# A change to a kernel

A Trainium2 kernel in Tile for eight cores. Each change is traced through the code before it is run; then its result is given, and at the end why.

## The inputs

From the reference program:

~~~python
kernel_name = 'mk_decoder_preln_d1_seqx_r4_2f26c4'
~~~

The reference program's inputs, by name, type and shape, before any split over the cores:

~~~text
x: bfloat16 [1, 2048, 256]
ctx_1024: bfloat16 [1, 1601, 256]
L0_attn_W_qkv: bfloat16 [256, 768]
L0_attn_b_qkv: bfloat16 [768]
L0_attn_ln_w: bfloat16 [256]
L0_attn_ln_b: bfloat16 [256]
L0_xattn_Wq: bfloat16 [256, 256]
L0_xattn_bq: bfloat16 [256]
L0_xattn_Wk: bfloat16 [256, 256]
L0_xattn_bk: bfloat16 [256]
L0_xattn_Wv: bfloat16 [256, 256]
L0_xattn_bv: bfloat16 [256]
L0_xattn_Wo: bfloat16 [256, 256]
L0_xattn_bo: bfloat16 [256]
L0_ffn_Wq: bfloat16 [256, 256]
L0_ffn_bq: bfloat16 [256]
L0_ffn_Wk: bfloat16 [256, 256]
L0_ffn_bk: bfloat16 [256]
L0_ffn_Wv: bfloat16 [256, 256]
L0_ffn_bv: bfloat16 [256]
L0_ffn_Wo: bfloat16 [256, 256]
L0_ffn_bo: bfloat16 [256]
L0_ffn_router_w: bfloat16 [256, 1]
L0_ffn_router_b: bfloat16 [1]
L0_ffn_W1: bfloat16 [4, 256, 1024]
L0_ffn_b1: bfloat16 [4, 1024]
L0_ffn_W2: bfloat16 [4, 1024, 256]
L0_ffn_b2: bfloat16 [4, 256]
L0_ffn_ln1_g: bfloat16 [256]
L0_ffn_ln1_b: bfloat16 [256]
L0_ffn_ln2_g: bfloat16 [256]
L0_ffn_ln2_b: bfloat16 [256]
~~~

## The kernel

This version passes the check below. Lines that stand in the diff are not repeated here, as marked.

~~~python
from contextlib import ExitStack
import ml_dtypes
import numpy as np
import concourse.bass as bass
from concourse import mybir
BF = mybir.dt.bfloat16
F32 = mybir.dt.float32
I32 = mybir.dt.int32
A = mybir.AluOpType
AF = mybir.ActivationFunctionType
ET = mybir.EngineType
GROUP = [list(range(8))]
EPS = 1e-5
KTX = 13
# ... lines 15 to 47 stand in the diff
    w = {k: v[tuple(slice(None) for _ in v.shape)] for k, v in ins.items()}
    V, S, G, T = nc.vector, nc.scalar, nc.gpsimd, nc.tensor
    def const_bf(name, arr):
        return nc.inline_tensor(np.ascontiguousarray(arr.astype(ml_dtypes.bfloat16)), name=name)
# ... lines 52 to 63 stand in the diff
        ptp = es.enter_context(tc.sbuf_pool(name="ptp", bufs=3))
        pss = es.enter_context(tc.psum_pool(name="pss", bufs=2))
        psm = es.enter_context(tc.psum_pool(name="psm", bufs=1))
        psa = es.enter_context(tc.psum_pool(name="psa", bufs=1))
        es.enter_context(tc.manual_schedule(engines={ET.PE, ET.Activation}))
        def C(name, shape, dt=BF):
            return cst.tile(shape, dt, name=name)
        def big(dt=F32):
            return pss.tile([128, 3, 512 if dt == F32 else 1024], dt, name="s")
        def misc(shape=(128, 512), dt=F32):
            return psm.tile(list(shape), dt, name="m")
        alt = [0]
        def early(shape=(128, 512), dt=F32):
# ... lines 77 to 108 stand in the diff
            nc.gpsimd.dma_start(
# ... lines 110 to 115 stand in the diff
        bc = {}
# ... lines 117 to 125 stand in the diff
        for i, n in enumerate(["Wq", "Wk", "Wv", "Wo"]):
            loadw(nc.sync, Wf[:, i], "L0_ffn_" + n)
# ... lines 128 to 155 stand in the diff
        wfk = C("wfk", [128, 2, 512])
        V.memset(wxq[:], 0.0)
        V.memset(wxk[:], 0.0)
        Vx = C("Vx", [128, KTX, 16, 17])
        V.memset(Vx[:, 0:12, :, 16:17], 1.0)
        V.memset(Vx[:, 12], 0.0)
# ... lines 162 to 180 stand in the diff
            mv = wk.tile([128, 2], F32, name="mv" + nm)
            V.bn_aggr(mv[:], st[:])
            ve = wk.tile([128, 1], F32, name="ve" + nm)
            if extra_var is None:
                V.tensor_scalar_add(ve[:], mv[:, 1:2], EPS)
            else:
                V.scalar_tensor_tensor(ve[:], extra_var, EPS, mv[:, 1:2], A.mult, A.add)
            rs = wk.tile([128, 1], F32, name="rs" + nm)
            powr(rs[:], ve[:], 1, mhalf)
            return mv[:, 0:1], rs[:]
        def layernorm(xin, dst, nm):
            m, r = stats(xin, nm)
            V.tensor_scalar(dst, xin, m, r, A.subtract, A.mult)
        def affine_ln(xin, dst, nm, gamma, resid, extra_var=None):
            m, r = stats(xin, nm, extra_var)
            tmp = wk.tile([128, 256], F32, name="aln")
            V.scalar_tensor_tensor(tmp[:], xin, m, gamma, A.subtract, A.mult)
            V.scalar_tensor_tensor(dst, tmp[:], r, resid, A.mult, A.add)
        def transpose2(src, dst, copy=None):
            p = misc((128, 2, 128), BF)
# ... lines 201 to 248 stand in the diff
            for c in range(2):
                for t in range(n):
                    T.transpose(p[:, c, t * 128 : t * 128 + 128], ctx[:, g0 + t, c * 128 : c * 128 + 128], ident[:])
            copy(cT[:, :, g0 * 128 : (g0 + n) * 128], p[:])
        KTx = C("KTx", [128, 4, 1664])
        def kx_fill(g, k0, n, alloc, on_act):
            p = alloc()
            for c in range(2):
                T.matmul(p[:, 0:n], wxk[:, c, g * 128 : g * 128 + 128], cT[:, c, k0 : k0 + n], start=c == 0, stop=c == 1)
            bias = bcol[:, 68 + g : 69 + g]
            if on_act:
                S.activation(KTx[:, g, k0 : k0 + n], p[:, 0:n], AF.Identity, bias=bias)
            else:
                V.tensor_scalar(KTx[:, g, k0 : k0 + n], p[:, 0:n], bias, None, A.add)
        def vx_fill(k, n, alloc, copy):
            p = alloc()
            for i in range(n):
# ... lines 266 to 325 stand in the diff
        x1 = C("x1", [128, 2, 256], F32)
        hT = C("hT", [128, 2, 2, 128])
        QTx = C("QTx", [128, 4, 256])
        QTf = C("QTf", [128, 4, 256])
        def q_fill(src, wq, bcols, dst, t, act_some=False):
            p = misc()
            for g in range(4):
                for c in range(2):
                    T.matmul(p[:, g * 128 : g * 128 + 128], wq[:, c, g * 128 : g * 128 + 128], src[:, c], start=c == 0, stop=c == 1)
            for g in range(4):
                d, s_, b_ = dst[:, g, t * 128 : t * 128 + 128], p[:, g * 128 : g * 128 + 128], bcol[:, bcols + g : bcols + g + 1]
                if act_some and g % 2:
# ... lines 338 to 364 stand in the diff
        def out_bias(Wo, bcols, i):
            p = misc()
            for c in range(2):
                T.matmul(p[0:1, 0:256], bvc[:, bcols + c : bcols + c + 1], Wo[:, c], start=c == 0, stop=False)
            T.matmul(p[0:1, 0:256], onesc[0:1], bo[:, i], start=False, stop=True)
            V.tensor_copy(ob[0:1, i], p[0:1, 0:256])
            V.tensor_tensor(ob[32:33, i], p[0:1, 0:256], ob[0:1, i], A.subtract)
        x2 = C("x2", [128, 2, 256], F32)
        src = C("src", [128, 2, 256], F32)
        srcT = C("srcT", [128, 2, 2, 128])
        ev = C("ev", [128, 2, 8, 256])
# ... lines 376 to 401 stand in the diff
            for g in range(4):
                for c in range(2):
                    T.matmul(p[:, g * 128 : g * 128 + 128], wxk[:, c, g * 128 : g * 128 + 128], cT[:, c, 1536:1664], start=c == 0, stop=c == 1)
            for g in range(4):
                V.tensor_scalar(KTx[:, g, 1536:1664], p[:, g * 128 : g * 128 + 128], bcol[:, 68 + g : 69 + g], None, A.add)
            yield
            p = misc()
            for c in range(2):
# ... lines 410 to 418 stand in the diff
            yield 5
# ... lines 420 to 436 stand in the diff
            V.reciprocal(rec[:], a3[:, :, 16:17])
            an = wk.tile([128, 256], BF, name="an")
            V.tensor_tensor(an[:].rearrange("p (h d) -> p h d", d=16), a3[:, :, 0:16], rec[:].to_broadcast([128, 16, 16]), A.mult)
            return an
        def out_proj(aT, Wo, i):
            p = misc()
            for c in range(2):
                T.matmul(p[:, 0:256], aT[:, c], Wo[:, c], start=c == 0, stop=False)
            T.matmul(p[:, 0:256], ones2[:], ob[:, i], start=False, stop=True)
            return p[:, 0:256]
        def cross_tail(t, an):
            yield 1
            aT = wk.tile([128, 2, 128], BF, name="aT")
            transpose2(an, aT[:])
            yield 1
            p = out_proj(aT, woT, 0)
            V.tensor_tensor(x2[:, t], p, x1[:, t], A.add)
            m, r = stats(x2[:, t], "2")
            sb = wk.tile([128, 256], BF, name="sb")
            V.tensor_scalar(sb[:], x2[:, t], m, r, A.subtract, A.mult)
            yield 2
            transpose2(sb, srcT[:, t])
            exchange(ev[:, t], srcT[:, t].rearrange("p c q -> p (c q)"))
# ... lines 460 to 465 stand in the diff
                for g in range(4):
                    p = misc()
                    for c in range(2):
                        T.matmul(p[:], wfk[:, c, g * 128 : g * 128 + 128], e4[:, q4 * 4 : q4 * 4 + 4, c], start=c == 0, stop=c == 1)
                    o = t * 1024 + q4 * 512
                    V.tensor_scalar(KTf[:, g, o : o + 512], p[:], bcol[:, 76 + g : 77 + g], None, A.add)
                    yield
                for r in range(q4 * 4, q4 * 4 + 4, 2):
                    p = misc()
                    for i in range(2):
                        for c in range(2):
# ... lines 477 to 483 stand in the diff
            yield 1
            aT = wk.tile([128, 2, 128], BF, name="aT")
            transpose2(an, aT[:])
            yield 1
            p = out_proj(aT, Wf[:, 3], 1)
            z = wk.tile([128, 256], F32, name="z")
            V.tensor_tensor(z[:], p, src[:, t], A.add)
            y = wk.tile([128, 256], F32, name="y")
            affine_ln(z[:], y[:], "3", bc["L0_ffn_ln1_g"][:], bc["L0_ffn_ln1_b"][:])
            yb = wk.tile([128, 256], BF, name="yb")
            V.tensor_copy(yb[:], y[:])
            yield 3
            yT = wk.tile([128, 2, 128], BF, name="yT")
            transpose2(yb, yT[:])
            ky = wk.tile([128, 1], F32, name="ky")
            yy = wk.tile([128, 256], F32, name="yy")
            V.scalar_tensor_tensor(yy[:], y[:], 1.0, rw[:], A.mult, A.mult, accum_out=ky[:])
            V.tensor_tensor(ky[:], ky[:], rb[:], A.add)
            ki = wk.tile([128, 1], I32, name="ki")
            V.tensor_copy(ki[:], ky[:])
            kf = wk.tile([128, 1], F32, name="kf")
            V.tensor_copy(kf[:], ki[:])
            gt = wk.tile([128, 1], F32, name="gt")
            V.tensor_tensor(gt[:], kf[:], ky[:], A.is_gt)
            V.tensor_tensor(kf[:], kf[:], gt[:], A.subtract)
            V.tensor_copy(ki[:], kf[:])
            V.tensor_single_scalar(ki[:], ki[:], 3, A.bitwise_and)
            V.tensor_copy(kf[:], ki[:])
            mk = wk.tile([128, 4], F32, name="mk")
            for e in range(4):
                V.tensor_single_scalar(mk[:, e : e + 1], kf[:], float(e), A.is_equal)
            yield 1
            hF = wk.tile([128, 4, 8, 128], BF, name="hF", tag="x8")
            nb = 3 if last else 1
            items = [(e, f) for e in range(4) for f in range(8)]
            for i0 in range(0, 32, 4 * nb):
                chunk = items[i0 : i0 + 4 * nb]
                pt = big() if last else misc()
                for i, (e, f) in enumerate(chunk):
                    dst = (pt[:, i // 4] if last else pt)[:, (i % 4) * 128 : (i % 4) * 128 + 128]
                    for c in range(2):
                        T.matmul(dst, W1[:, e, c, f * 128 : f * 128 + 128], yT[:, c], start=c == 0, stop=c == 1)
                for i, (e, f) in enumerate(chunk):
                    dst = (pt[:, i // 4] if last else pt)[:, (i % 4) * 128 : (i % 4) * 128 + 128]
                    bias = bcol[:, e * 8 + f : e * 8 + f + 1]
                    if last and i % 2:
                        S.activation(hF[:, e, f], dst, AF.Relu, bias=bias)
                    else:
                        V.tensor_scalar(hF[:, e, f], dst, bias, 0.0, A.add, A.max)
# ... lines 533 to 541 stand in the diff
            V.tensor_tensor(x2b[:], x2[:, t], bc["L0_ffn_ln2_b"][:], A.add)
            o = wk.tile([128, 256], BF, name="o")
            affine_ln(y[:], o[:], "4", bc["L0_ffn_ln2_g"][:], x2b[:])
# ... lines 545 to 599 stand in the diff
        bg.drain()
~~~

## The check

Each version is built for the chip and then run in the instruction-level simulator with its race detector on. The run must end, and the outputs must be finite and agree with the reference within bounds. A version can fail by a data race, a semaphore race, a deadlock, NaN or inf, wrong values, a read of memory that it has not written, or a refusal by the build. The simulator fills memory that was never written with NaN and refuses most reads of bytes that still belong to an earlier tile. Tile gives a tile its slot at its first write; tiles of one tag take their slots in the order in which the code first writes them, while other ready work may be reordered; a deadlock over slots is found when the kernel is built.

## Change 1, to the kernel above

~~~diff
--- before.py
+++ after.py
@@ -15,33 +15,31 @@
 def input_shard_spec():
     return {}
 class Background:
+    HOLD = -1
     def __init__(self):
         self.tasks = []
         self.now = 0
+        self.held = None
     def add(self, gen):
         self.tasks.append([gen, self.now])
-    def step(self, cap):
-        done = 0
-        progress = True
-        while done < cap and progress:
-            progress = False
-            for t in list(self.tasks):
-                if done >= cap:
-                    break
-                if t[1] > self.now:
-                    continue
+    def one(self, force=False):
+        for t in [self.held] if self.held else list(self.tasks):
+            while force or t[1] <= self.now:
                 try:
                     d = next(t[0])
-                    t[1] = self.now + (d or 0)
-                    done += 1
-                    progress = True
                 except StopIteration:
                     self.tasks.remove(t)
-                    progress = True
+                    break
+                self.held = t if d == self.HOLD else None
+                t[1] = self.now + max(d or 0, 0)
+                return True
+        return False
+    def tick(self):
         self.now += 1
     def drain(self):
         while self.tasks:
-            self.step(100)
+            if not self.one():
+                self.tick()
 def kernel(tc, ins, outs):
     nc = tc.nc
     out = outs[0][:, :, :]
@@ -52,12 +50,10 @@
     ident_d = const_bf("c_ident", np.eye(128, dtype=np.float32))
     pp, cc_ = np.arange(128)[:, None], np.arange(192)[None]
     mB = ((cc_ - pp >= 0) & (cc_ - pp < 64)) / 128.0
-    mA = np.zeros((128, 64))
-    mA[:64] = ((np.arange(64)[None] - np.arange(64)[:, None] + 64) < 64) / 128.0
-    mask_d = const_bf("c_mask", np.concatenate([mA, mB, mB[:, :128]], 1))
-    flag = np.zeros((8, 128), np.float32)
-    flag[1:, :64] = 1
-    flag_d = nc.inline_tensor(flag, name="c_flag")
+    mask_d = const_bf("c_mask", mB)
+    mA = np.zeros((8, 64, 64))
+    mA[1:] = ((np.arange(64)[None] - np.arange(64)[:, None] + 64) < 64) / 128.0
+    maskh_d = const_bf("c_maskh", mA.reshape(512, 64))
     with ExitStack() as es:
         cst = es.enter_context(tc.sbuf_pool(name="cst", bufs=1))
         wk = es.enter_context(tc.sbuf_pool(name="wk", bufs=2))
@@ -77,32 +73,28 @@
             alt[0] ^= 1
             return psm.tile(list(shape), dt, name="m") if alt[0] else psa.tile(list(shape), dt, name="acc")
         pid = nc.sync.partition_id()
-        pida = nc.scalar.partition_id()
-        xo = C("xo", [128, 2, 256])
-        xh = C("xh", [128, 256])
-        V.memset(xh[64:128], 0.0)
-        nc.sync.dma_start(out=xo[:], in_=w["x"][0, bass.ds(pid * 256, 256), :].rearrange("(t p) c -> p t c", p=128))
+        zz = C("zz", [128, 512])
+        V.memset(zz[:], 0.0)
         ident = C("ident", [128, 128])
-        nc.gpsimd.dma_start(out=ident[:], in_=ident_d[:])
-        nc.scalar.dma_start(out=xh[0:64], in_=w["x"][0, bass.ds((pida * 256 + 1984) % 2048, 64), :])
+        nc.scalar.dma_start(out=ident[:], in_=ident_d[:])
         Wqkv = C("Wqkv", [128, 2, 768])
         nc.scalar.dma_start(out=Wqkv[:], in_=w["L0_attn_W_qkv"].rearrange("(c p) o -> p c o", p=128))
-        hflag = C("hflag", [128, 1], F32)
-        nc.sync.dma_start(out=hflag[:], in_=flag_d[bass.ds(pid, 1), :].rearrange("o p -> p o"))
-        waug = C("waug", [128, 768])
-        V.memset(waug[:], 0.0)
-        nc.sync.dma_start(out=waug[1:2], in_=w["L0_attn_b_qkv"].rearrange("(o c) -> o c", o=1))
-        mask = C("mask", [128, 384])
-        nc.scalar.dma_start(out=mask[:], in_=mask_d[:])
+        xo = C("xo", [128, 2, 256])
+        xh = C("xh", [64, 256])
+        nc.sync.dma_start(out=xo[:], in_=w["x"][0, bass.ds(pid * 256, 256), :].rearrange("(t p) c -> p t c", p=128))
+        nc.sync.dma_start(out=xh[:], in_=w["x"][0, bass.ds((pid * 256 + 1984) % 2048, 64), :])
+        maskh = C("maskh", [64, 64])
+        nc.sync.dma_start(out=maskh[:], in_=maskh_d[bass.ds(pid * 64, 64), :])
         Wx = C("Wx", [128, 4, 2, 256])
         def loadw(eng, dst, n):
             eng.dma_start(out=dst, in_=w[n].rearrange("(c p) o -> p c o", p=128))
-        loadw(nc.sync, Wx[:, 0], "L0_xattn_Wq")
+        loadw(nc.scalar, Wx[:, 0], "L0_xattn_Wq")
         loadw(nc.scalar, Wx[:, 1], "L0_xattn_Wk")
+        S.preload_act_table(AF.Exp)
+        waug = C("waug", [2, 768])
+        nc.sync.dma_start(out=waug[1:2], in_=w["L0_attn_b_qkv"].rearrange("(o c) -> o c", o=1))
+        mask = C("mask", [128, 192])
         ctx = wk.tile([128, 13, 256], BF, name="ctx", tag="x8")
-        V.memset(ctx[64:128, 12], 0.0)
-        nc.sync.dma_start(out=ctx[:, 0:4], in_=w["ctx_1024"][0, 0:512, :].rearrange("(t p) c -> p t c", p=128))
-        loadw(nc.scalar, Wx[:, 2], "L0_xattn_Wv")
         brow = C("brow", [128, 128])
         V.memset(brow[:], 0.0)
         for i, n in enumerate(["L0_xattn_bq", "L0_xattn_bk", "L0_ffn_bq", "L0_ffn_bk"]):
@@ -110,6 +102,9 @@
                 out=brow[64 + 4 * i : 68 + 4 * i].rearrange("g (j d) -> g j d", d=32)[:, :, 0:16],
                 in_=w[n].rearrange("(g j d) -> g j d", j=4, d=16),
             )
+        nc.sync.dma_start(out=ctx[:, 0:4], in_=w["ctx_1024"][0, 0:512, :].rearrange("(t p) c -> p t c", p=128))
+        nc.sync.dma_start(out=mask[:], in_=mask_d[:])
+        loadw(nc.sync, Wx[:, 2], "L0_xattn_Wv")
         nc.sync.dma_start(out=brow[0:32], in_=w["L0_ffn_b1"].rearrange("e (f p) -> (e f) p", p=128))
         nc.sync.dma_start(out=brow[32:34], in_=w["L0_xattn_bv"].rearrange("(c p) -> c p", p=128))
         nc.sync.dma_start(out=brow[34:36], in_=w["L0_ffn_bv"].rearrange("(c p) -> c p", p=128))
@@ -117,9 +112,11 @@
         def load_bc(eng, n):
             bc[n] = C("bc_" + n, [128, 256])
             eng.dma_start(out=bc[n][:], in_=w[n].partition_broadcast(128))
-        load_bc(nc.scalar, "L0_attn_ln_w")
-        load_bc(nc.scalar, "L0_attn_ln_b")
-        nc.sync.dma_start(out=ctx[:, 4:12], in_=w["ctx_1024"][0, 512:1536, :].rearrange("(t p) c -> p t c", p=128))
+        load_bc(nc.sync, "L0_attn_ln_b")
+        load_bc(nc.sync, "L0_attn_ln_w")
+        nc.sync.dma_start(out=ctx[:, 4:8], in_=w["ctx_1024"][0, 512:1024, :].rearrange("(t p) c -> p t c", p=128))
+        nc.sync.dma_start(out=ctx[:, 8:12], in_=w["ctx_1024"][0, 1024:1536, :].rearrange("(t p) c -> p t c", p=128))
+        V.memset(ctx[64:128, 12], 0.0)
         nc.sync.dma_start(out=ctx[0:65, 12], in_=w["ctx_1024"][0, 1536:1601, :])
         loadw(nc.sync, Wx[:, 3], "L0_xattn_Wo")
         Wf = C("Wf", [128, 4, 2, 256])
@@ -128,28 +125,25 @@
         bo = C("bo", [1, 2, 256])
         nc.sync.dma_start(out=bo[:, 0], in_=w["L0_xattn_bo"].rearrange("(o c) -> o c", o=1))
         nc.sync.dma_start(out=bo[:, 1], in_=w["L0_ffn_bo"].rearrange("(o c) -> o c", o=1))
-        b2 = C("b2", [128, 4, 256])
-        G.memset(b2[:], 0.0)
+        b2 = C("b2", [1, 4, 256])
         for n in ["L0_ffn_ln1_g", "L0_ffn_ln1_b", "L0_ffn_ln2_g", "L0_ffn_ln2_b"]:
             load_bc(nc.sync, n)
         rw = C("rw", [128, 256])
         nc.sync.dma_start(out=rw[:], in_=w["L0_ffn_router_w"].rearrange("c o -> (c o)").partition_broadcast(128))
         rb = C("rb", [128, 1])
         nc.sync.dma_start(out=rb[:], in_=w["L0_ffn_router_b"].partition_broadcast(128))
-        nc.sync.dma_start(out=b2[0:1], in_=w["L0_ffn_b2"].rearrange("(o e) c -> o e c", o=1))
+        nc.sync.dma_start(out=b2[:], in_=w["L0_ffn_b2"].rearrange("(o e) c -> o e c", o=1))
         W1 = C("W1", [128, 4, 2, 1024])
         W2 = C("W2", [128, 4, 8, 256])
         for e in range(4):
             nc.sync.dma_start(out=W1[:, e], in_=w["L0_ffn_W1"][e].rearrange("(c p) f -> p c f", p=128))
             nc.sync.dma_start(out=W2[:, e], in_=w["L0_ffn_W2"][e].rearrange("(f p) o -> p f o", p=128))
+        onesc = C("onesc", [128, 1])
+        V.memset(onesc[:], 1.0)
         mhalf = C("mhalf", [128, 4], F32)
         G.memset(mhalf[:], -0.5)
         phalf = C("phalf", [128, 4], F32)
         G.memset(phalf[:], 0.5)
-        ms = C("ms", [128, 3, 128])
-        V.memset(ms[:], 0.0)
-        onesc = C("onesc", [128, 1])
-        V.memset(onesc[:], 1.0)
         wxq = C("wxq", [128, 2, 512])
         wxk = C("wxk", [128, 2, 512])
         wfq = C("wfq", [128, 2, 512])
@@ -162,19 +156,14 @@
         V.memset(Vx[0:64, 12, :, 16:17], 1.0)
         V.memset(Vx[64:65, 12, :, 16:17], 1.0)
         Vf = C("Vf", [128, 16, 16, 17])
-        V.memset(Vf[:, :, :, 16:17], 1.0)
         ones2 = C("ones2", [128, 128])
         G.memset(ones2[:], 0.0)
         G.memset(ones2[0:1], 1.0)
         G.memset(ones2[32:33], 1.0)
-        zz = C("zz", [128, 272])
-        G.memset(zz[:], 0.0)
-        G.memset(wfq[:], 0.0)
-        G.memset(wfk[:], 0.0)
         ob = C("ob", [128, 2, 256])
         G.memset(ob[:], 0.0)
         def powr(dst, src, n, half):
-            G.tensor_tensor(dst, src, half[:, 0:n], A.pow)
+            G.tensor_tensor(dst, src, half[0 : dst.shape[0], 0:n], A.pow)
         def stats(xin, nm, extra_var=None):
             st = wk.tile([128, 6], F32, name="st" + nm)
             V.bn_stats(st[:], xin)
@@ -201,48 +190,60 @@
             for c in range(2):
                 T.transpose(p[:, c], src[:, c * 128 : c * 128 + 128], ident[:])
             (copy or V.tensor_copy)(dst, p[:])
-        xT = C("xT", [128, 2, 384])
-        pt0 = big(BF)
+        warm = big()
+        for i in range(9):
+            T.matmul(warm[:, i % 3], zz[:, 0:128], zz[:], start=True, stop=True)
+        pcs = warm
+        for a, b in ((0, 512), (512, 768)):
+            for c in range(2):
+                T.matmul(pcs[0:1, a // 512, 0 : b - a], onesc[:], Wqkv[:, c, a:b], start=c == 0, stop=c == 1)
+        xT = C("xT", [128, 2, 320])
+        ptA = early((128, 2, 192), BF)
         for c in range(2):
             cs = slice(c * 128, c * 128 + 128)
-            T.transpose(pt0[:, 0, c * 256 : c * 256 + 128], xh[:, cs], ident[:])
-            T.transpose(pt0[:, 0, c * 256 + 128 : c * 256 + 256], xo[:, 0, cs], ident[:])
-        S.copy(xT[:, :, 0:256], pt0[:, 0, 0:512].rearrange("p (c t) -> p c t", c=2))
-        for c in range(2):
-            cs = slice(c * 128, c * 128 + 128)
-            T.transpose(pt0[:, 1, c * 128 : c * 128 + 128], xo[:, 1, cs], ident[:])
-        S.copy(xT[:, :, 256:384], pt0[:, 1, 0:256].rearrange("p (c t) -> p c t", c=2))
-        mv0 = C("mv0", [128, 3, 2], F32)
-        st0 = C("st0", [128, 3, 6], F32)
-        for t, s_ in ((1, xo[:, 0]), (0, xh[:]), (2, xo[:, 1])):
-            V.bn_stats(st0[:, t], s_)
-            V.bn_aggr(mv0[:, t], st0[:, t])
-        ve0 = C("ve0", [128, 3], F32)
-        V.tensor_scalar_add(ve0[:], mv0[:, :, 1], EPS)
-        sd0 = C("sd0", [128, 3], F32)
-        powr(sd0[:], ve0[:], 3, phalf)
-        V.tensor_copy(ms[:, :, 0], mv0[:, :, 0])
-        rv0 = C("rv0", [128, 3], F32)
-        V.reciprocal(rv0[:], ve0[:])
-        V.tensor_scalar(rv0[:, 0:1], rv0[:, 0:1], hflag[:], None, A.mult)
-        V.tensor_copy(ms[:, :, 1], sd0[:])
-        pcs = big()
-        for a, b in ((0, 512), (512, 768)):
-            for c in range(2):
-                T.matmul(pcs[0:1, a // 512, 0 : b - a], onesc[:], Wqkv[:, c, a:b], start=c == 0, stop=c == 1)
+            T.transpose(ptA[:, c, 0:64], xh[:, cs], ident[0:64, 0:64])
+            T.transpose(ptA[:, c, 64:192], xo[:, 0, cs], ident[:])
         S.mul(waug[0:1, 0:512], pcs[0:1, 0], -1.0)
         S.mul(waug[0:1, 512:768], pcs[0:1, 1, 0:256], -1.0)
+        for c in range(2):
+            S.copy(xT[:, c, 0:192], ptA[:, c])
+        ptB = early((128, 2, 128), BF)
+        for c in range(2):
+            T.transpose(ptB[:, c], xo[:, 1, c * 128 : c * 128 + 128], ident[:])
+        S.copy(xT[:, :, 192:320], ptB[:])
+        mv0 = C("mv0", [128, 3, 2], F32)
+        V.memset(mv0[:, 0], 1.0)
+        st0 = C("st0", [128, 3, 6], F32)
+        ve0 = C("ve0", [128, 3], F32)
+        sd0 = C("sd0", [128, 3], F32)
+        rv0 = C("rv0", [128, 3], F32)
+        ms = C("ms", [128, 3, 2])
+        aug = C("aug", [2, 320])
+        def row_stats(t, x_, n):
+            V.bn_stats(st0[0:n, t], x_)
+            V.bn_aggr(mv0[0:n, t], st0[0:n, t])
+        def row_std(a, b):
+            V.tensor_scalar_add(ve0[:, a:b], mv0[:, a:b, 1], EPS)
+            powr(sd0[:, a:b], ve0[:, a:b], b - a, phalf)
+            V.tensor_copy(ms[:, a:b, 0], mv0[:, a:b, 0])
+            V.reciprocal(rv0[:, a:b], ve0[:, a:b])
+            V.tensor_copy(ms[:, a:b, 1], sd0[:, a:b])
+        row_stats(1, xo[:, 0], 128)
+        row_stats(0, xh[:], 64)
+        row_std(0, 2)
+        row_stats(2, xo[:, 1], 128)
+        row_std(2, 3)
         woT = C("woT", [128, 2, 256])
         wvT = C("wvT", [128, 2, 256])
-        def transpose_w(i, dst, pad):
-            p = early((128, 2, 256), BF)
+        def transpose_w(i, dst, pad, alloc=early, copy=None):
+            p = alloc((128, 2, 256), BF)
             for ic in range(2):
                 for oc in range(2):
                     T.transpose(p[:, ic, oc * 128 : oc * 128 + 128], Wx[:, i, oc, ic * 128 : ic * 128 + 128], ident[:])
             if pad:
-                S.copy(dst[:].rearrange("p c (h d) -> p c h d", d=32)[:, :, :, 0:16], p[:].rearrange("p c (h d) -> p c h d", d=16))
+                (copy or S.copy)(dst[:].rearrange("p c (h d) -> p c h d", d=32)[:, :, :, 0:16], p[:].rearrange("p c (h d) -> p c h d", d=16))
             else:
-                S.copy(dst[:], p[:])
+                (copy or S.copy)(dst[:], p[:])
         cT = wk.tile([128, 2, 1664], BF, name="cT", tag="x8")
         def transpose_ctx(g0, n, alloc, copy):
             p = alloc((128, 2, n * 128), BF)
@@ -266,60 +267,72 @@
                 for c in range(2):
                     T.matmul(p[:, i * 256 : i * 256 + 256], cT[:, c, (k + i) * 128 : (k + i) * 128 + 128], wvT[:, c], start=c == 0, stop=c == 1)
             copy(Vx[:, k : k + n, :, 0:16], p[:, 0 : n * 256].rearrange("p (k h d) -> p k h d", k=n, d=16))
-        qT = C("qT", [128, 2, 256], F32)
-        kT = C("kT", [128, 2, 384], F32)
+        qT = C("qT", [128, 2, 2, 128], F32)
+        kT = C("kT", [128, 2, 320], F32)
         v0 = C("v0", [128, 3, 256], F32)
-        sT = C("sT", [128, 3, 256], F32)
-        V.memset(sT[:, 0, 64:128], 0.0)
-        V.memset(sT[:, 1, 192:256], 0.0)
+        sT = C("sT", [128, 2, 192], F32)
         pq = big()
-        def qk_mm(step, first, last):
-            for o in range(2):
-                os_ = slice(o * 128, o * 128 + 128)
-                l, r = (Wqkv[:, step, os_], xT[:, step, 128:384]) if step < 2 else (waug[:, os_], aug[:, 128:384])
-                T.matmul(pq[:, 0, o * 256 : o * 256 + 256], l, r, start=first and o == 0, stop=last, skip_group_check=True)
-            for o in range(2):
-                os_ = slice(256 + o * 128, 256 + o * 128 + 128)
-                l, r = (Wqkv[:, step, os_], xT[:, step]) if step < 2 else (waug[:, os_], aug[:])
-                T.matmul(pq[:, 1 + o, 0:384], l, r, start=first, stop=last, skip_group_check=True)
-        qk_mm(0, True, False)
-        qk_mm(1, False, False)
+        pv = big()
+        TOK = ((0, 64), (64, 192), (192, 320))
+        def qk_mm(step, t, first, last):
+            q0, q1 = TOK[1 + t]
+            k0, k1 = (0, 192) if t == 0 else (192, 320)
+            for i, (wof, a, b, bank, off) in enumerate(((0, q0, q1, 2 * t, 0), (256, k0, k1, 1 + t, 256 * t))):
+                n = b - a
+                for o in range(2):
+                    ws = slice(wof + o * 128, wof + o * 128 + 128)
+                    l, r = (Wqkv[:, step, ws], xT[:, step, a:b]) if step < 2 else (waug[:, ws], aug[:, a:b])
+                    st = first and o == 0 and (t == 0 or i == 0)
+                    T.matmul(pq[:, bank, off + o * n : off + o * n + n], l, r, start=st, stop=last, skip_group_check=True)
+        def v_mm(t, steps):
+            a, b = TOK[t]
+            for c in steps:
+                l, r = (xT[:, c, a:b], Wqkv[:, c, 512:768]) if c < 2 else (aug[:, a:b], waug[:, 512:768])
+                T.matmul(pv[0 : b - a, t, 0:256], l, r, start=c == 0, stop=c == 2, skip_group_check=True)
+        qk_mm(0, 0, True, False)
+        qk_mm(1, 0, False, False)
+        v_mm(1, (0, 1))
+        v_mm(0, (0, 1))
+        paug = early((2, 320), BF)
+        for t in (1, 0):
+            n = TOK[t][1] - TOK[t][0]
+            T.transpose(paug[:, slice(*TOK[t])], ms[0:n, t], ident[0:n, 0:n])
+        S.copy(aug[:, 0:192], paug[:, 0:192])
+        qk_mm(0, 1, True, False)
+        qk_mm(1, 1, False, False)
+        v_mm(2, (0, 1))
+        qk_mm(2, 0, False, True)
+        v_mm(1, (2,))
+        v_mm(0, (2,))
+        V.tensor_copy(qT[:, :, 0], pq[:, 0, 0:256].rearrange("p (o q) -> p o q", o=2))
+        S.copy(kT[:, :, 0:192], pq[:, 1, 0:384].rearrange("p (o q) -> p o q", o=2))
+        V.tensor_scalar(v0[:, 1], pv[:, 1, 0:256], rv0[:, 1:2], None, A.mult)
+        V.tensor_scalar(v0[0:64, 0], pv[0:64, 0, 0:256], rv0[0:64, 0:1], None, A.mult)
+        T.transpose(paug[:, 192:320], ms[:, 2], ident[:])
+        S.copy(aug[:, 192:320], paug[:, 192:320])
         transpose_w(0, wxq, True)
+        psc = early()
+        for c in range(2):
+            T.matmul(psc[:, 0:128], kT[:, c, 64:192], qT[:, c, 0], start=c == 0, stop=c == 1)
+        for c in range(2):
+            T.matmul(psc[0:64, 128:192], kT[:, c, 0:64], qT[:, c, 0, 0:64], start=c == 0, stop=c == 1)
+        V.tensor_tensor(sT[:, 0, 0:128], psc[:, 0:128], mask[:, 0:128], A.mult)
+        V.tensor_tensor(sT[0:64, 0, 128:192], psc[0:64, 128:192], maskh[:], A.mult)
+        qk_mm(2, 1, False, True)
+        S.copy(qT[:, :, 1], pq[:, 2, 0:256].rearrange("p (o q) -> p o q", o=2))
+        S.copy(kT[:, :, 192:320], pq[:, 2, 256:512].rearrange("p (o q) -> p o q", o=2))
+        v_mm(2, (2,))
+        po = big()[:, 0, 0:256]
+        T.matmul(po, sT[:, 0, 0:128], v0[:, 1], start=True, stop=False, skip_group_check=True)
+        T.matmul(po[0:64], sT[0:64, 0, 128:192], v0[0:64, 0], start=False, stop=True, skip_group_check=True)
+        S.activation(v0[:, 2], pv[:, 2, 0:256], AF.Copy, scale=rv0[:, 2:3])
         transpose_w(1, wxk, True)
-        for t in range(3):
-            T.transpose(pt0[:, 2, t * 128 : t * 128 + 128], ms[:, t], ident[:])
-        aug = C("aug", [128, 384])
-        S.copy(aug[:], pt0[:, 2, 0:384])
-        qk_mm(2, False, True)
-        V.tensor_copy(qT[:].rearrange("p a b -> p (a b)"), pq[:, 0])
-        S.copy(kT[:], pq[:, 1:3, 0:384])
-        pv = big()
-        for t in range(3):
-            dst = pv[:, t, 0:256]
-            ts = slice(t * 128, t * 128 + 128)
-            for c in range(2):
-                T.matmul(dst, xT[:, c, ts], Wqkv[:, c, 512:768], start=c == 0, stop=False)
-            T.matmul(dst, aug[:, ts], waug[:, 512:768], start=False, stop=True)
-            V.tensor_scalar(v0[:, t], dst, rv0[:, t : t + 1], None, A.mult)
         pb = early((128, 128), BF)
         T.transpose(pb[:], brow[:], ident[:])
         bcol = C("bcol", [128, 128], F32)
         S.copy(bcol[:], pb[:])
         bvc = C("bvc", [128, 4])
         S.copy(bvc[:], pb[:, 32:36])
-        psc = big()
-        for c in range(2):
-            T.matmul(psc[:, 1, 0:192], kT[:, c, 128:256], qT[:, c, 0:192], start=c == 0, stop=c == 1)
-        for c in range(2):
-            T.matmul(psc[:, 0, 0:64], kT[:, c, 0:128], qT[:, c, 0:64], start=c == 0, stop=c == 1)
-        V.tensor_tensor(sT[:, 1, 0:192], psc[:, 1, 0:192], mask[:, 64:256], A.mult)
-        V.tensor_tensor(sT[:, 0, 0:64], psc[:, 0, 0:64], mask[:, 0:64], A.mult)
-        transpose_ctx(0, 4, early, S.copy)
-        po = big()
-        T.matmul(po[:, 0, 0:256], sT[:, 1, 0:128], v0[:, 1], start=True, stop=False)
-        T.matmul(po[:, 0, 0:256], sT[:, 0, 0:128], v0[:, 0], start=False, stop=True)
-        for c in range(2):
-            T.matmul(psc[:, 2, 0:128], kT[:, c, 256:384], qT[:, c, 128:256], start=c == 0, stop=c == 1)
         xb = C("xb", [128, 2, 256], F32)
         for t in range(2):
             G.tensor_tensor(xb[:, t], xo[:, t], bc["L0_attn_ln_b"][:], A.add)
@@ -338,27 +351,20 @@
                     S.activation(d, s_, AF.Identity, bias=b_)
                 else:
                     V.tensor_scalar(d, s_, b_, None, A.add)
-        def stage1_norm(t):
-            affine_ln(po[:, t, 0:256], x1[:, t], "o", bc["L0_attn_ln_w"][:], xb[:, t], extra_var=ve0[:, 1 + t : 2 + t])
-            h = wk.tile([128, 256], BF, name="h")
-            layernorm(x1[:, t], h[:], "1")
-            return h
-        h0 = stage1_norm(0)
-        V.tensor_tensor(sT[:, 2, 0:128], psc[:, 2, 0:128], mask[:, 256:384], A.mult)
+        affine_ln(po, x1[:, 0], "o", bc["L0_attn_ln_w"][:], xb[:, 0], extra_var=ve0[:, 1:2])
+        h0 = wk.tile([128, 256], BF, name="h")
+        layernorm(x1[:, 0], h0[:], "1")
+        transpose_ctx(0, 4, early, S.copy)
+        transpose_w(2, wvT, False)
         for g in range(4):
             kx_fill(g, 0, 512, early, True)
-        transpose_w(2, wvT, False)
-        T.matmul(po[:, 1, 0:256], sT[:, 1, 128:256], v0[:, 1], start=True, stop=False)
-        T.matmul(po[:, 1, 0:256], sT[:, 2, 0:128], v0[:, 2], start=False, stop=True)
         vx_fill(0, 2, early, S.copy)
         vx_fill(2, 2, early, S.copy)
-        transpose_ctx(4, 4, early, S.copy)
-        for g in range(4):
-            kx_fill(g, 512, 512, early, True)
         transpose2(h0, hT[:, 0], S.copy)
         q_fill(hT[:, 0], wxq, 64, QTx, 0, True)
-        po1 = wk.tile([128, 256], F32, name="po1")
-        V.tensor_copy(po1[:], po[:, 1, 0:256])
+        V.memset(wfq[:], 0.0)
+        V.memset(wfk[:], 0.0)
+        V.memset(Vf[:, :, :, 16:17], 1.0)
         for c in range(2):
             G.tensor_copy(wfk[:, c].rearrange("p (h d) -> p h d", d=32)[:, :, 0:16], Wf[:, 1, c].rearrange("p (h d) -> p h d", d=16))
             G.tensor_copy(wfq[:, c].rearrange("p (h d) -> p h d", d=32)[:, :, 0:16], Wf[:, 0, c].rearrange("p (h d) -> p h d", d=16))
@@ -376,26 +382,28 @@
         KTf = C("KTf", [128, 4, 2048])
         eo = C("eo", [128, 2, 8, 256])
         bg = Background()
-        ready = set()
+        ready = set(("x", k) for k in range(4))
+        HOLD = Background.HOLD
         def exchange(dst, mine):
             with tc.collective(replica_groups=GROUP, shared_outs=[dst], sems=1) as cc:
                 (recv,) = cc.sems
                 cc.remote_dma_broadcast_einops(dst, mine, remote_sem=recv, repeat="R p f -> S p R f")
                 cc.wait_inc(recv, 16, acquire=[dst])
+        def ctx_chunk(k):
+            transpose_ctx(k, 4, misc, V.tensor_copy)
+            yield
+            for g in range(4):
+                kx_fill(g, k * 128, 512, misc, False)
+                yield
+            vx_fill(k, 2, misc, V.tensor_copy)
+            ready.update((("x", k), ("x", k + 1)))
+            yield
+            vx_fill(k + 2, 2, misc, V.tensor_copy)
+            ready.update((("x", k + 2), ("x", k + 3)))
+            yield
         def x_prep():
-            vx_fill(4, 2, misc, V.tensor_copy)
-            yield
-            vx_fill(6, 2, misc, V.tensor_copy)
-            yield
-            transpose_ctx(8, 4, misc, V.tensor_copy)
-            yield
-            for g in range(4):
-                kx_fill(g, 1024, 512, misc, False)
-                yield
-            vx_fill(8, 2, misc, V.tensor_copy)
-            yield
-            vx_fill(10, 2, misc, V.tensor_copy)
-            yield
+            yield from ctx_chunk(4)
+            yield from ctx_chunk(8)
             transpose_ctx(12, 1, misc, V.tensor_copy)
             yield
             p = misc()
@@ -410,9 +418,29 @@
                 T.matmul(p[:, 0:256], cT[:, c, 1536:1664], wvT[:, c], start=c == 0, stop=c == 1)
             V.tensor_copy(Vx[0:64, 12, :, 0:16], p[0:64, 0:256].rearrange("p (h d) -> p h d", d=16))
             V.tensor_copy(Vx[64:65, 12, :, 0:16], p[64:65, 0:256].rearrange("p (h d) -> p h d", d=16))
+            ready.add(("x", 12))
+            yield
+            transpose_w(3, woT, False, misc, V.tensor_copy)
+            yield 1
+            out_bias(woT, 0, 0)
+            yield 1
+            out_bias(Wf[:, 3], 2, 1)
             yield
         def stage1_b():
-            yield 4
+            yield 1
+            p = misc()
+            for c in range(2):
+                T.matmul(p[:, 0:128], kT[:, c, 192:320], qT[:, c, 1], start=c == 0, stop=c == 1)
+            for c in range(2):
+                T.matmul(p[:, 128:192], kT[:, c, 64:192], qT[:, c, 1, 0:64], start=c == 0, stop=c == 1)
+            V.tensor_tensor(sT[:, 1, 0:128], p[:, 0:128], mask[:, 0:128], A.mult)
+            V.tensor_tensor(sT[:, 1, 128:192], p[:, 128:192], mask[:, 128:192], A.mult)
+            yield 1
+            p = misc()
+            T.matmul(p[:, 0:256], sT[:, 1, 0:128], v0[:, 2], start=True, stop=False, skip_group_check=True)
+            T.matmul(p[0:64, 0:256], sT[:, 1, 128:192], v0[:, 1], start=False, stop=True, skip_group_check=True)
+            po1 = wk.tile([128, 256], F32, name="po1")
+            V.tensor_copy(po1[:], p[:, 0:256])
             affine_ln(po1[:], x1[:, 1], "o", bc["L0_attn_ln_w"][:], xb[:, 1], extra_var=ve0[:, 2:3])
             h = wk.tile([128, 256], BF, name="h")
             layernorm(x1[:, 1], h[:], "1")
@@ -420,17 +448,8 @@
             transpose2(h, hT[:, 1])
             yield 1
             q_fill(hT[:, 1], wxq, 64, QTx, 1)
-            yield 1
-            p = misc((128, 2, 256), BF)
-            for ic in range(2):
-                for oc in range(2):
-                    T.transpose(p[:, ic, oc * 128 : oc * 128 + 128], Wx[:, 3, oc, ic * 128 : ic * 128 + 128], ident[:])
-            V.tensor_copy(woT[:], p[:])
-            yield 1
-            out_bias(woT, 0, 0)
-            yield 1
-            out_bias(Wf[:, 3], 2, 1)
-            yield
+            ready.add("q1")
+            yield 1
         def attn_norm(acc):
             a3 = acc[:].rearrange("p (h d) -> p h d", d=17)
             rec = wk.tile([128, 16, 1], F32, name="rec")
@@ -460,6 +479,7 @@
             V.tensor_scalar(src[:, t], x2[:, t], m, r, A.subtract, A.mult)
             yield 1
             q_fill(srcT[:, t], wfq, 72, QTf, t)
+            ready.add("f%d" % t)
             yield 3
             e4 = ev[:, t].rearrange("p r (c q) -> p r c q", c=2)
             for q4 in range(2):
@@ -477,7 +497,7 @@
                             T.matmul(p[:, i * 256 : i * 256 + 256], e4[:, r + i, c], Wf[:, 2, c], start=c == 0, stop=c == 1)
                     k = t * 8 + r
                     V.tensor_copy(Vf[:, k : k + 2, :, 0:16], p[:].rearrange("p (k h d) -> p k h d", k=2, d=16))
-                    ready.update((k, k + 1))
+                    ready.update((("f", k), ("f", k + 1)))
                     yield
         def ffn_tail(t, an):
             last = t == 1
@@ -533,9 +553,11 @@
                 yield 1
             for e in range(4):
                 p = misc()
+                T.matmul(p[:, 0:256], ones2[0:1], b2[0:1, e], start=True, stop=False)
                 for f in range(8):
-                    T.matmul(p[:, 0:256], hF[:, e, f], W2[:, e, f], start=f == 0, stop=False)
-                T.matmul(p[:, 0:256], ones2[0:32], b2[0:32, e], start=False, stop=True) if False else T.matmul(p[:, 0:256], ones2[:], b2[:, e], start=False, stop=True)
+                    T.matmul(p[:, 0:256], hF[:, e, f], W2[:, e, f], start=False, stop=f == 7)
+                    if f == 3 and not last:
+                        yield HOLD
                 V.scalar_tensor_tensor(y[:], p[:, 0:256], mk[:, e : e + 1], y[:], A.mult, A.add)
                 yield 1
             x2b = wk.tile([128, 256], F32, name="x2b")
@@ -545,55 +567,76 @@
             exchange(eo[:, t], o[:])
             nc.sync.dma_start(out=out[0].rearrange("(r t p) c -> p t r c", r=8, t=2)[:, t], in_=eo[:, t])
             yield
-        groups = [
-            (QTx, 0, KTx, Vx, range(KTX), cross_tail),
-            (QTx, 1, KTx, Vx, range(KTX), cross_tail),
-            (QTf, 0, KTf, Vf, range(16), ffn_tail),
-            (QTf, 1, KTf, Vf, range(16), ffn_tail),
+        XS = (QTx, KTx, Vx, "x")
+        FS = (QTf, KTf, Vf, "f")
+        ident32 = C("ident32", [128, 128], F32)
+        G.tensor_copy(ident32[:], ident[:])
+        segs = [
+            (XS, 0, range(13), cross_tail, None),
+            (XS, 1, range(13), cross_tail, None),
+            (FS, 0, range(8), None, None),
+            (FS, 1, range(3), None, None),
+            (FS, 0, range(8, 16), ffn_tail, 2),
+            (FS, 1, range(3, 16), ffn_tail, 3),
         ]
-        banks = [(gi, k, j) for gi, g in enumerate(groups) for k in g[4] for j in range(4)]
-        left = [len(g[4]) * 4 for g in groups]
-        accs = {}
+        banks = [(si, k, j) for si, g in enumerate(segs) for k in g[2] for j in range(4)]
+        left = [len(g[2]) * 4 for g in segs]
+        accs, kept = {}, {}
         pending = []
         bg.add(x_prep())
         bg.add(stage1_b())
         def emit_pv():
             while pending:
-                gi, k, j, pt, b = pending[0]
-                if gi not in accs:
+                si, k, j, pt, b = pending[0]
+                (_, _, Vv, _), t, _, after, start = segs[si]
+                if si not in accs:
                     acc = psa.tile([128, 272], F32, name="acc")
-                    T.matmul(acc[:], zz[:, 0:128], zz[:], start=True, stop=False, skip_group_check=True)
-                    accs[gi] = acc
-                acc = accs[gi]
-                Vv = groups[gi][3]
+                    if start is None:
+                        T.matmul(acc[:], zz[:, 0:128], zz[:, 0:272], start=True, stop=False, skip_group_check=True)
+                    else:
+                        T.matmul(acc[:], ident32[:], kept[start][:], start=True, stop=False, skip_group_check=True)
+                    accs[si] = acc
+                acc = accs[si]
                 for g in range(4):
                     h = 4 * g + j
                     T.matmul(acc[:, h * 17 : h * 17 + 17], pt[:, b, g * 128 : g * 128 + 128], Vv[:, k, h, :], start=False, stop=False, skip_group_check=True)
                 pending.pop(0)
-                left[gi] -= 1
-                if left[gi] == 0:
-                    an = attn_norm(acc)
-                    bg.add(groups[gi][5](groups[gi][1], an))
+                left[si] -= 1
+                if left[si] == 0:
+                    if after is None:
+                        kept[si] = C("kept%d" % si, [128, 272], F32)
+                        V.tensor_copy(kept[si][:], acc[:])
+                    else:
+                        bg.add(after(t, attn_norm(acc)))
                     if pending:
                         break
         prev = []
         for u in range(0, len(banks), 3):
             grp = banks[u : u + 3]
             n = len(grp)
-            while any(gi >= 2 and k not in ready for gi, k, j in grp):
-                bg.step(2)
+            def blocked():
+                for si, k, j in grp:
+                    nm, t = segs[si][0][3], segs[si][1]
+                    if (nm, k) not in ready or (nm == "f" and "f%d" % t not in ready) or (nm == "x" and t == 1 and "q1" not in ready):
+                        return True
+            while blocked():
+                if not bg.one():
+                    bg.tick()
+                    if not bg.tasks:
+                        raise RuntimeError("nothing left to unblock")
             s = big()
             for g in range(4):
-                for b, (gi, k, j) in enumerate(grp):
-                    QT, t, KT = groups[gi][0:3]
+                for b, (si, k, j) in enumerate(grp):
+                    (QT, KT, _, _), t = segs[si][0:2]
                     r = slice(32 * j, 32 * j + 32)
                     T.matmul(s[:, b, g * 128 : g * 128 + 128], KT[r, g, k * 128 : k * 128 + 128], QT[r, g, t * 128 : t * 128 + 128], start=True, stop=True)
             pt = ptp.tile([128, 3, 512], BF, name="pt")
             S.activation(pt[:, 0:n], s[:, 0:n], AF.Exp, scale=0.25)
-            bg.step(2)
+            bg.one()
+            bg.tick()
             pending.extend(prev)
             emit_pv()
-            prev = [(gi, k, j, pt, b) for b, (gi, k, j) in enumerate(grp)]
+            prev = [(si, k, j, pt, b) for b, (si, k, j) in enumerate(grp)]
         pending.extend(prev)
         emit_pv()
         emit_pv()
~~~

### Trace

1. The diff, in order.
- `Background`: `step(cap)` becomes `one`/`tick`, with `HOLD` and `held`.
- Constants: `mask_d` shrinks to `mB` [128,192]. `maskh_d` [512,64] replaces the flag.
- Loads are reordered. `xh` is [64,256], `waug` [2,768], `b2` [1,4,256], `zz` [128,512]. `S.preload_act_table` is new.
- Memsets of `wfq`, `wfk`, `Vf` move later, and `onesc` moves.
- Prologue: `warm`/`pcs`, `ptA`, `ptB`, `paug`; `xT`/`aug` are 320 columns; `ms` is [128,3,2]. `pq` and `pv` (tag "s") are refilled per token block, and `psc` and `po` are rebuilt.
- Background tasks: `ctx_chunk`, `x_prep` (now with `woT` and `out_bias`), `stage1_b` (now with the block 1 scores), and string or tuple `ready` keys.
- `ffn_tail`: the bias matmul comes first, and `yield HOLD` falls in mid-accumulation on tag "m".
- Loop: six `segs`, `kept2`/`kept3`, `ident32`.

2. Masks. The old `mask[:, 64:256]` was `mB`, which is now `mask[:, 0:192]`. The halo mask is true where `j - i + 64 < 64`, so j < i, over 128, with core 0 zeroed. Rows `pid*64 .. +64` of the reshaped [512,64] are that core's. The zero on core 0 replaces `rv0 * hflag`. Block 1 uses keys 192:320 with `mask[:, 0:128]`, and keys 64:192 with its first 64 queries and `mask[:, 128:192]`. That is the same band and closes.

3. PSUM tag "s" (two slots of three banks). First writes run `warm`, `pq`, `pv`, `po`.
- `pv` needs `warm` gone. Its last readers are the two `S.mul(waug[0:1...` lines, which precede `v_mm(1, (0, 1))`.
- `po` needs `pq` gone. `S.copy(kT[:, :, 192:320], pq[:, 2, 256:512]...)` precedes it.
- `pv` is still read after `po` is written, by `S.activation(v0[:, 2], pv[:, 2...`. `pv` sits in the other slot.
- The loop's first `s` takes `pv`'s slot, and the second waits for `affine_ln(po, ...)`, which depends on neither. No cycle.

4. Tags "m" and "acc" through `early`. The order is `ptA` m, `ptB` acc, `paug` m, `transpose_w(0)` acc, `psc` m, `transpose_w(1)` acc, `pb` m, `transpose_ctx` acc, `transpose_w(2)` m, then four `kx_fill` and two `vx_fill` alternating. Does `paug` outlive a later "m"? Its last read, `S.copy(aug[:, 192:320], ...)`, precedes `psc`. Closed.

5. Written-bits in `pq`. For t=0, q is in bank 0 at 0:256 and k in bank 1 at 0:384, each with a start at o=0. For t=1, q is in bank 2 at 0:256 and k in bank 2 at 256:512. `st` is true only for i=0, o=0, so one clear covers the bank. The Trainium skill's PSUM page says a matmul without the first flag overwrites where the bit is clear and adds where it is set. Hence step 0 overwrites the other three column ranges, and steps 1 and 2 add. Would a second start in bank 2 destroy a partial sum? There is none. `pv` gives each block its own bank. In `psc` the second group's start clears bits only after the first group has finished, and the data stays.

6. `po[0:64]` with start false: the full 128-row matmul set the bits of all 256 columns, so rows 0:64 accumulate. K=64 begins at partition 0, overlapping the previous row tile rather than forming a disjoint concurrent one. `stage1_b` has the same shape with K=128. Closed.

7. Never-written bytes.
- `mv0[:, 0]` is memset to 1.0, and rows 0:64 are then replaced. `row_std(0, 2)` thus reads finite values on 128 rows.
- `waug` row 0 comes from ACT and row 1 from a DMA. `aug` 0:192 and 192:320 are both copied before their `qk_mm(2, ...)`.
- `v0[0:64, 0]`, `pv[0:64, 0]` and `sT[0:64, 0, 128:192]` are read only over rows written.
- `wfq`/`wfk` are memset before the `G.tensor_copy` lines. `onesc` and `zz` are memset before the warm-up matmuls.
- `ones2[0:1]` is the memset-1.0 row and `b2[0:1, e]` the DMA row.
All closed.

8. Operands. Transposes of `ms[0:n, t]` give [2,n] bf16 with n 64 or 128, at even, word-aligned columns, so the pair-writing rule for 2-byte transposes on that PSUM page is harmless. `ident[0:64, 0:64]` matches the 64-row `xh`. `ident32` and `kept` are both fp32, and 272 fp32 fit a bank. VectorE instructions take one PSUM input each (`psc` with `mask`, `po` with `gamma`). The body of `S.preload_act_table` is not printed, and no printed line speaks against it.

9. `yield HOLD` keeps `p` of tag "m" (one buffer) open. Can another task write "m" between f=3 and f=4? `one` sets `self.held = t`, and the next call iterates `[self.held]` only. Its due time is `now + max(-1, 0)`, so it is eligible at once. After f=7 comes `yield 1`, which resets `held`. Between the two halves the loop writes in PSUM only "s" and "acc", which do not wait on "m". No slot cycle.

10. `woT` and `ob` before `out_proj`. `x_prep` is first in the list and yields nothing until `transpose_w(3, ...)`, so `stage1_b` starts only at that tick, a. The `out_bias` calls fall at a+1 and a+2. `stage1_b` waits 1, 1, 5 and 1 ticks before `ready.add("q1")`. Group u=51 holds bank 51 (seg 0) and banks 52, 53 (seg 1), so it blocks for "q1". `cross_tail(0)` is added only afterwards, from the `emit_pv` of u=54. Both writes are therefore traced first.

11. `segs` by hand: 52, 52, 32, 12, 32 and 52 banks. Seg 2 begins at bank 104, inside u=102. `cross_tail(0)` is long queued and supplies f0 and keys 0..7. Seg 1 finishes emission in u=105, which adds `cross_tail(1)`. Seg 3 begins at bank 136 and needs "f1", so its producer exists. Seg 4 (bank 148) needs keys 8..15 from the same task. Can `blocked` spin forever? Each failed `one` ticks, and the task due becomes eligible. No.

12. `acc` has one buffer. At `left[si] == 0` the accumulator is normalised or copied to `kept`, then `break`; the next seg's first write follows that read. Seg 4 starts from `kept[2]` and seg 5 from `kept[3]`, set when segs 2 and 3 end. Row t matches: 0 with 2, 1 with 3. Keys 0..7 plus 8..15, and 0..2 plus 3..15, cover 16 each once. The last boundary lies well before the end, so the closing `emit_pv` calls empty `pending`.

13. Tag "x8" (two slots): `ctx`, `cT`, then `hF` twice. `ctx` and `cT` are last read in `x_prep`, before ("x", 12), which seg 0 requires; `ffn_tail` comes after seg 4. `ffn_tail(1)` uses `big()` only after the loop, since its task is added by the closing emission. Closed.

14. Space: `ident32` 512 B, `kept` 2176 B and `zz` 480 B are added. About 1536 B (`sT`), 756 (`ms`), 512 (`kT`), 384 (`mask`) and more go. There is no net growth.

15. Weighing: no fault is found. The riskiest access is the split accumulation of `p` across `yield HOLD`, closed by `for t in [self.held] if self.held else list(self.tasks)`. Next is the shared bank 2 of `pq`, closed by the single start. What remains open is builder behaviour around unseen helpers. The forecast is a pass.

Verdict before the run: it passes the check (chance of passing: 77 in 100).

### Result

The version passed the check.

## Why change 1 passed

A near version deadlocked:

~~~text
concourse.bass_interp.DeadlockException: Deadlock detected!
Tile s_319 (needed by I-320, InstMatmult from kernel.py::316) is waiting for a slot of tag 's' (without tag= or offset=, a tile's tag is its name) of pool 'pss' (bufs=2); all of that tag's slots are held by s_273, s_274.
If the tiles on a line above must be live at the same time, raise bufs= for their tag or give some of them another tag.
Core 0, ins I-321, InstMatmult from kernel.py::316 deadlocked waiting for instruction I-320, InstMatmult from kernel.py::316 to start in instruction I-321
[cut]
~~~

From that version to this one:

~~~diff
--- before.py
+++ after.py
@@ -312,20 +312,20 @@
         S.copy(aug[:, 192:320], paug[:, 192:320])
         transpose_w(0, wxq, True)
-        psc = big()
+        psc = early()
         for c in range(2):
-            T.matmul(psc[:, 0, 0:128], kT[:, c, 64:192], qT[:, c, 0], start=c == 0, stop=c == 1)
+            T.matmul(psc[:, 0:128], kT[:, c, 64:192], qT[:, c, 0], start=c == 0, stop=c == 1)
         for c in range(2):
-            T.matmul(psc[0:64, 1, 0:64], kT[:, c, 0:64], qT[:, c, 0, 0:64], start=c == 0, stop=c == 1)
-        V.tensor_tensor(sT[:, 0, 0:128], psc[:, 0, 0:128], mask[:, 0:128], A.mult)
-        V.tensor_tensor(sT[0:64, 0, 128:192], psc[0:64, 1, 0:64], maskh[:], A.mult)
-        transpose_w(1, wxk, True)
-        T.matmul(psc[:, 2, 0:256], sT[:, 0, 0:128], v0[:, 1], start=True, stop=False, skip_group_check=True)
-        T.matmul(psc[0:64, 2, 0:256], sT[0:64, 0, 128:192], v0[0:64, 0], start=False, stop=True, skip_group_check=True)
-        po = psc[:, 2, 0:256]
+            T.matmul(psc[0:64, 128:192], kT[:, c, 0:64], qT[:, c, 0, 0:64], start=c == 0, stop=c == 1)
+        V.tensor_tensor(sT[:, 0, 0:128], psc[:, 0:128], mask[:, 0:128], A.mult)
+        V.tensor_tensor(sT[0:64, 0, 128:192], psc[0:64, 128:192], maskh[:], A.mult)
         qk_mm(2, 1, False, True)
-        v_mm(2, (2,))
         S.copy(qT[:, :, 1], pq[:, 2, 0:256].rearrange("p (o q) -> p o q", o=2))
         S.copy(kT[:, :, 192:320], pq[:, 2, 256:512].rearrange("p (o q) -> p o q", o=2))
+        v_mm(2, (2,))
+        po = big()[:, 0, 0:256]
+        T.matmul(po, sT[:, 0, 0:128], v0[:, 1], start=True, stop=False, skip_group_check=True)
+        T.matmul(po[0:64], sT[0:64, 0, 128:192], v0[0:64, 0], start=False, stop=True, skip_group_check=True)
         S.activation(v0[:, 2], pv[:, 2, 0:256], AF.Copy, scale=rv0[:, 2:3])
+        transpose_w(1, wxk, True)
         pb = early((128, 128), BF)
         T.transpose(pb[:], brow[:], ident[:])
~~~

Tag "s" of `pss` has two slots. After `warm`, they hold `pq` and `pv`, both still unfinished when the block 0 scores are computed. A third "s" tile can be written only after one of them has had its last read.

`psc = early()` keeps the scores off that tag. The next "s" tile, `po = big()[:, 0, 0:256]`, is written after `qk_mm(2, 1, False, True)` and the two `S.copy` lines that empty `pq`. `pv` may stay live until `S.activation(v0[:, 2], ...)`.

The near version had `psc = big()` before `qk_mm(2, 1, False, True)` and `v_mm(2, (2,))`. Its message names I-320, a matmul from line 316 needing `s_319`, with both slots held by `s_273` and `s_274`. By the line numbers of the diff, line 316 of the near version is the first `psc` matmul, so `s_319` is `psc`, and the two holders are the tiles made before it, `pq` and `pv`. The matmuls that finish `pq` and `pv` come after it in the PE order, which `manual_schedule` appears to keep as written. Neither slot could be freed, so the build found a cycle.

The deciding rule comes from the message and the pool line `bufs=2`: a tile waits for a slot, and a holder releases it only after its last access. `psc` in tag "m" waits only for `paug`, whose last read `S.copy(aug[:, 192:320], paug[:, 192:320])` stands earlier.

The trace in hindsight. The forecast was right. Steps 3 and 4 decided it: step 3 places the `pq` copies before `po`, and step 4 puts `psc` in tag "m" after the last read of `paug`.

Step 10's "yields nothing until `transpose_w(3, ...)`" holds only as "yields no delay": `x_prep` yields 17 times before it, 7 per `ctx_chunk` and 3 more, all bare and so due at once. Step 10 is false in that `stage1_b` starts at tick a. `transpose_w(3, ...)` is reached by the single `bg.one()` of u=42, and at a+1 and a+2 the single call goes again to `x_prep`, which is first in the list and due. `stage1_b` starts at a+3, while u=51 is blocked, after both `out_bias` calls. The conclusion that both writes are traced before `cross_tail(0)` stands.

Step 8 left the body of `S.preload_act_table` open; the pass settles that the build accepts it. The pass also settles the slot orders of steps 3, 4, 9, 12 and 13 for the build. A run on a chip: not run.

To carry over. When a prologue is reordered on an engine whose order is fixed, list each PSUM tag's live tiles at every new first write, and check that the instructions finishing the slot's holder stand before that write, not behind it on the same engine.
